# A change to a kernel

A Trainium2 kernel in raw Bass. Each change is traced through the code before it is run; then its result is given, and at the end why.

## The inputs

From the reference program:

~~~python
kernel_name = 'mk_adj_resnorm_d2_adj_r2_2b12ed'
_drawn_inputs = setup_inputs
def setup_inputs(seed: int=0):
    np.random.seed(seed)
    _w = jnp.asarray
    def _rec_inputs():
        import jax
        import jax.numpy as jnp
        _gk = jax.random.key(seed)
        x = -0.000929 + 1 * jax.random.normal(jax.random.fold_in(_gk, 1), (2048, 128), jnp.float32)
        _w = (1.0 + jnp.arange(2048, dtype=jnp.float32)) ** (-0.5)
        _w = _w / _w.mean()
        _pij = jnp.clip(0.000976562 * _w[:, None] * _w[None, :], 0.0, 1.0)
        _a = jax.random.uniform(jax.random.fold_in(_gk, 2), (2048, 2048)) < _pij
        _a = jnp.logical_or(_a, jnp.eye(2048, dtype=bool))
        _af = _a.astype(jnp.float32)
        _af = _af * jax.random.uniform(jax.random.fold_in(_gk, 3), (2048, 2048), jnp.float32, 0.05, 1)
        adj = _af
        return (x, adj)
    x, adj = _rec_inputs()
    def _L0_gnn_setup():
        import jax, jax.numpy as jnp
        import numpy as np
        N = 4096
        D = 128
        key = jax.random.key(seed)
        kx, ka, kw1, kw2 = jax.random.split(key, 4)
        x = jax.random.normal(kx, (N, D), dtype=jnp.float32)
        A = jax.random.uniform(ka, (N, N), dtype=jnp.float32)
        s = 0.05
        W1 = jax.random.normal(kw1, (D, D), dtype=jnp.float32) * s
        b1 = jnp.zeros((D,), dtype=jnp.float32)
        W2 = jax.random.normal(kw2, (D, D), dtype=jnp.float32) * s
        b2 = jnp.zeros((D,), dtype=jnp.float32)
        return {'x': x, 'A': A, 'W1': W1, 'b1': b1, 'W2': W2, 'b2': b2}
    _L0_gnn_all = _L0_gnn_setup()
    _L0_gnn_in = {k: v for k, v in _L0_gnn_all.items() if k in ('W1', 'b1', 'W2', 'b2')}
    del _L0_gnn_all
    def _L1_gnn_setup():
        import jax, jax.numpy as jnp
        import numpy as np
        N = 4096
        F_IN = 128
        FILTERS = 128
        EDGE_PROB = 0.004
        key = jax.random.key(seed)
        k_x, k_a, k_w1, k_w2, k_w3 = jax.random.split(key, 5)
        x = jax.random.normal(k_x, (N, F_IN), dtype=jnp.float32)
        A = (jax.random.uniform(k_a, (N, N)) < EDGE_PROB).astype(jnp.float32)
        scale = 1.0 / np.sqrt(F_IN)
        W1 = jax.random.normal(k_w1, (F_IN, FILTERS), dtype=jnp.float32) * scale
        W2 = jax.random.normal(k_w2, (F_IN, FILTERS), dtype=jnp.float32) * scale
        W3 = jax.random.normal(k_w3, (F_IN, FILTERS), dtype=jnp.float32) * scale
        return {'x': x, 'A': A, 'W1': W1, 'W2': W2, 'W3': W3}
    _L1_gnn_all = _L1_gnn_setup()
    _L1_gnn_in = {k: v for k, v in _L1_gnn_all.items() if k in ('W1', 'W2', 'W3')}
    del _L1_gnn_all
    return {'x': x, 'adj': adj, 'L0_gnn_W1': _L0_gnn_in['W1'], 'L0_gnn_b1': _L0_gnn_in['b1'], 'L0_gnn_W2': _L0_gnn_in['W2'], 'L0_gnn_b2': _L0_gnn_in['b2'], 'L1_gnn_W1': _L1_gnn_in['W1'], 'L1_gnn_W2': _L1_gnn_in['W2'], 'L1_gnn_W3': _L1_gnn_in['W3']}
def setup_inputs(seed=0):
    import zlib
    import numpy as np
    out = dict(_drawn_inputs(seed))
    spreads = {'L0_gnn_b1': (0.0, 0.1), 'L0_gnn_b2': (0.0, 0.1)}
    factors = {}
    for name, (base, spread) in spreads.items():
        noise = np.random.default_rng([zlib.crc32(name.encode()), seed]).standard_normal(out[name].shape)
        drawn = base * np.exp(spread * noise) if base else spread * noise
        out[name] = jnp.asarray(drawn.astype(out[name].dtype))
    for name, factor in factors.items():
        out[name] = (out[name] * factor).astype(out[name].dtype)
    return out
~~~

## The kernel

This version passes the check below. Lines that stand in the diff are not repeated here, as marked.

~~~python
from contextlib import ExitStack
import concourse.bass as bass
from concourse import mybir
P = 128
N = 2048
D = 128
TILES = N // P
CHUNK = 512
CHUNKS = N // CHUNK
TPC = CHUNK // P
GROUPS = 4
STREAMED = TILES // GROUPS - 1
BLOCKS = GROUPS * STREAMED
RING = 4
HOPS = 5
NORMED = (1, 4)
# ... lines 17 to 24 stand in the diff
F32 = mybir.dt.float32
F32R = mybir.dt.float32r
ALU = mybir.AluOpType
ACT = mybir.ActivationFunctionType
# ... lines 29 to 43 stand in the diff
             for hop in LIFTS for c in range(CHUNKS)}
    steps = []
    for at, step in enumerate(order):
        steps.append(step)
        if at in after:
# ... lines 49 to 75 stand in the diff
    return [(hop, c) for later in range(OVERHANG + RING) for hop, c in posts(n, later) if hop in NORMED
            and later == (norm_plan(hop, c)[part] if at is None else norm_plan(hop, c)[part][at])]
# ... lines 78 to 84 stand in the diff
            at = place[0]
            size = 4
            for n in shape[1:]:
                size *= n
            place[0] += (size + 31) // 32 * 32
            return nc.alloc_sbuf_tensor_at(name, shape, dt, offset=at)
        def psum(name, shape, dt=F32):
            return ctx.enter_context(nc.psum_tensor(name, shape, dt))
# ... lines 93 to 98 stand in the diff
        ring_high = sb("ring_high", [P, RING, CHUNK], F32R)
        ring_low = sb("ring_low", [P, RING, CHUNK], F32R)
        operand_high = sb("operand_high", [P, 2, TILES, D], F32R)
        operand_low = sb("operand_low", [P, 2, TILES, D], F32R)
        nodes = sb("nodes", [P, TILES, D])
        chunk_t = sb("chunk_t", [P, CHUNK])
        par = sb("par", [P, PARAMS])
        lift_high = sb("lift_high", [P, len(LIFTS), D], F32R)
        lift_raw = nc.alloc_sbuf_tensor_at("lift_raw", [P, len(LIFTS), D], F32, offset=place[0])
        lift_low = sb("lift_low", [P, len(LIFTS), D], F32R)
        ident = sb("ident", [P, P])
# ... lines 110 to 116 stand in the diff
        filters = psum("filters", [P, CHUNKS, CHUNK])
        pair = psum("pair", [P, 2, CHUNK])
        turned = psum("turned", [P, TPC, D])
# ... lines 120 to 126 stand in the diff
        warm_ready = sem("warm_ready")
        ident_zero = sem("ident_zero")
        ident_ready = sem("ident_ready")
        high_ready = sem("high_ready")
        low_ready = sem("low_ready")
        high_used = sem("high_used")
        low_used = sem("low_used")
        resident_high_ready = sem("resident_high_ready")
        resident_low_ready = sem("resident_low_ready")
        lift_high_ready = sem("lift_high_ready")
        lift_low_ready = sem("lift_low_ready")
        chunk_summed = sem("chunk_summed")
        chunk_evacuated = sem("chunk_evacuated")
        post_multiplied = sem("post_multiplied")
        operand_high_ready = sem("operand_high_ready")
        operand_low_ready = sem("operand_low_ready")
# ... lines 143 to 149 stand in the diff
        shift_ready = sem("shift_ready")
        normalised = sem("normalised")
        last_normalised = sem("last_normalised")
        out_stored = sem("out_stored")
        block = ctx.enter_context(nc.Block())
        half_tiles = TPC // HALVES
        last_hop_groups = [slice(c * TPC, (c + 1) * TPC) for c in range(CHUNKS - 1)]
        last_hop_groups += [slice(t, t + half_tiles) for t in range(TILES - TPC, TILES, half_tiles)]
        last_banks = [weighted, turned]
        halves = [slice(h * half_tiles, (h + 1) * half_tiles) for h in range(HALVES)]
        whole_groups = len(NORMED) * CHUNKS - 1
        def sums_of(hop, c):
            if hop in (0, 1, 4):
                return filters[:, c, :]
            if hop == 2:
                return filters[:, 3, :] if c == 2 else pair[:, c % 3, :]
            return pair[:, (c + 1) % 2, :]
        def operands(hop, c):
            return len(X_GROUPS) + hop * CHUNKS + c + 1
        def residuals(hop, c):
            return NORMED.index(hop) * CHUNKS + c + 1
# ... lines 171 to 177 stand in the diff
                return resident_in[c][j]
            return adj_in[c][j * STREAMED + (i if alone(c, k) else 0)]
# ... lines 180 to 189 stand in the diff
                j, i = k // (STREAMED + 1), k % (STREAMED + 1)
                if i == STREAMED:
                    sp.dma_start(resident_raw[:, c, j, :], a_t[c, :, k, :]).then_inc(arrival(c, k), 16)
                elif alone(c, k):
                    sp.dma_start(adj[:, c, j * STREAMED + i, :], a_t[c, :, k, :]).then_inc(arrival(c, k), 16)
# ... lines 195 to 219 stand in the diff
                    sp.wait_ge(normalised, (CHUNKS + n + 1) * TPC)
                else:
                    sp.wait_ge(last_normalised, n - CHUNKS + 2)
                sp.dma_start(out_rows[:, tiles, :], nodes[:, tiles, :]).then_inc(out_stored, 16)
            sp.wait_ge(out_stored, 16 * len(last_hop_groups))
        @block.gpsimd
        def _(pool):
            nc.gpsimd.memset(ident[:], 0.0).then_inc(ident_zero, 1)
            pool.wait_ge(ident_zero, 1)
            nc.gpsimd.affine_select(out=ident[:], in_=ident[:], compare_op=ALU.not_equal, fill=1.0, base=0,
                                    pattern=[[-1, P]], channel_multiplier=1).then_inc(ident_ready, 1)
            nc.gpsimd.memset(exponent[:], -0.5).then_inc(exponent_ready, 1)
            pool.wait_ge(exponent_ready, 1)
            for m in range((whole_groups + 1) * HALVES):
                n, half = m // HALVES, m % HALVES
                part = halves[half]
                if n:
                    pool.wait_ge(normalised, (n - 1) * TPC + (half + 1) * half_tiles)
# ... lines 238 to 252 stand in the diff
                elif hop == 2:
                    pe.wait_ge(residual_added, CHUNKS)
            def post(hop, c):
                pe.wait_ge(chunk_evacuated, hop * CHUNKS + c + 1)
                if (hop, c) == (1, 0):
                    pe.wait_ge(ident_ready, 1)
                elif (hop, c) == (3, 0):
                    pe.wait_ge(layer_1_in, 16)
                elif (hop, c) == (0, 0):
                    pe.wait_ge(layer_0_in, 16)
                bank_free(hop, c)
                for t in range(TPC):
                    tile = chunk_t[:, t * P:(t + 1) * P]
                    if hop in (0, 3):
                        w = V3 if hop else W2
                        last = nc.tensor.matmul(weighted[:, t, :], tile, par[:, w:w + D], start=True, stop=True)
                    else:
                        last = nc.tensor.transpose(turned[:, t, :], tile, ident[:])
                last.then_inc(post_multiplied, 1)
# ... lines 272 to 286 stand in the diff
                else:
                    a_high, a_low = resident_high[:, c, j, :], resident_low[:, c, j, :]
                    if hop == 0:
                        pe.wait_ge(resident_high_ready, residents(c, k))
                nc.tensor.matmul(bank, y_low, a_high, start=first, stop=False)
                used = nc.tensor.matmul(bank, y_high, a_high, start=False, stop=False)
                if i < STREAMED:
                    used.then_inc(high_used, 1)
                    pe.wait_ge(low_ready, n + 1)
                elif hop == 0:
                    pe.wait_ge(resident_low_ready, residents(c, k))
                used = nc.tensor.matmul(bank, y_high, a_low, start=False, stop=last)
                if i < STREAMED:
                    used.then_inc(low_used, 1)
                if k == TILES - 1:
                    used.then_inc(chunk_summed, 1)
            def warm():
                nc.tensor.matmul(turned[:, 0, :], chunk_t[:, 0:P], chunk_t[:, 0:P], start=True, stop=True)
            pe.wait_ge(warm_ready, 1)
# ... lines 306 to 321 stand in the diff
                if at < FIRST:
                    warm()
            pe.wait_ge(residual_added, residuals(HOPS - 1, CHUNKS - 2))
            for half in range(HALVES):
                bank = last_banks[half]
                tiles = last_hop_groups[CHUNKS - 1 + half]
                nc.tensor.matmul(bank[:, 0:half_tiles, :], ident[:], nodes[:, tiles, :], start=True, stop=False)
                pe.wait_ge(chunk_evacuated, HOPS * CHUNKS + half)
                for t in range(half_tiles):
                    k = half * half_tiles + t
                    last = nc.tensor.matmul(bank[:, t, :], chunk_t[:, k * P:(k + 1) * P], ident[:],
                                            start=False, stop=(t == half_tiles - 1))
                last.then_inc(post_multiplied, 1)
# ... lines 335 to 352 stand in the diff
                    nc.scalar.activation(chunk_t[:], sums_of(hop, c), ACT.Copy, scale=1.0 / 3.0
                                         ).then_inc(chunk_evacuated, 1)
            def operand_tiles(hop, c):
                part = slice(c * TPC, (c + 1) * TPC)
                if hop == 1:
                    act.wait_ge(normalised, (c + 1) * TPC)
                    source = nodes[:, part, :]
                else:
                    act.wait_ge(post_multiplied, hop * CHUNKS + c + 1)
                    source = turned[:] if hop == 2 else weighted[:]
# ... lines 363 to 376 stand in the diff
                    act.wait_ge(shift_ready, half_of(hop, c, t // half_tiles) + 1)
                nc.scalar.activation(tile, tile, ACT.Identity, bias=shift[:, t:t + 1], scale=rstd[:, t:t + 1]
                                     ).then_inc(normalised, 1)
            def visits(n):
                for hop, c in evacuations(n):
                    evacuate(hop, c)
                for hop, c in posts(n, 0):
                    if hop in (0, 2, 3):
                        operand_tiles(hop, c)
                for t in range(TPC):
                    for hop, c in norms(n, "apply", t):
                        norm_apply(hop, c, t)
                for hop, c in norms(n, "high"):
                    if hop == 1:
                        operand_tiles(hop, c)
# ... lines 392 to 405 stand in the diff
                        act.wait_ge(high_used, n - RING + 1)
                        act.wait_ge(low_ready, n - RING + 1)
                    if k == WIDE:
                        act.wait_ge(chunk_summed, hop * CHUNKS + c + 1)
                        source = sums_of(hop, c)
                    else:
                        if hop == 0:
                            act.wait_ge(arrival(c, k), 16)
                        source = adj[:, c, j * STREAMED + i, :]
                    nc.scalar.activation(ring_high[:, n % RING, :], source, ACT.Copy).then_inc(high_ready, 1)
                    n += 1
                elif hop == 0:
                    act.wait_ge(arrival(c, k), 16)
                    nc.scalar.activation(resident_high[:, c, j, :], resident_raw[:, c, j, :], ACT.Copy
                                         ).then_inc(resident_high_ready, 1)
            for n in range(ITEMS, ITEMS + OVERHANG):
                visits(n)
            act.wait_ge(chunk_summed, HOPS * CHUNKS)
            act.wait_ge(post_multiplied, HOPS * CHUNKS - 1)
            for half in range(HALVES):
                part = slice(half * half_tiles * P, (half + 1) * half_tiles * P)
                nc.scalar.activation(chunk_t[:, part], filters[:, CHUNKS - 1, part], ACT.Copy, scale=1.0 / 3.0
                                     ).then_inc(chunk_evacuated, 1)
        @block.vector
        def _(dve):
# ... lines 431 to 437 stand in the diff
                for t in range(half_tiles):
                    last = nc.vector.bn_stats(stats[:, half * half_tiles + t, :], rows[:, t, :])
                last.then_inc(stats_ready, 1)
            def norm_moments(hop, c, half):
# ... lines 442 to 460 stand in the diff
                high, low = operand_high[:, (hop + 1) % 2, part, :], operand_low[:, (hop + 1) % 2, part, :]
# ... lines 462 to 477 stand in the diff
                        residual(hop, c)
                for hop, c in posts(n, 1):
                    if hop in (0, 2, 3):
                        operand_tiles(hop, c)
                for half in range(HALVES):
                    for hop, c in norms(n, "stats", half):
                        first = c * TPC + half * half_tiles
                        dve.wait_ge(residual_added, residuals(hop, c))
# ... lines 486 to 505 stand in the diff
                        dve.wait_ge(low_used, n - RING + 1)
                    dve.wait_ge(high_ready, n + 1)
                    source = sums_of(hop, c) if k == WIDE else adj[:, c, j * STREAMED + i, :]
                    nc.vector.tensor_tensor(ring_low[:, n % RING, :], source, ring_high[:, n % RING, :].bitcast(F32),
                                            ALU.subtract).then_inc(low_ready, 1)
                    n += 1
                elif hop == 0:
                    dve.wait_ge(resident_high_ready, residents(c, k))
                    nc.vector.tensor_tensor(resident_low[:, c, j, :], resident_raw[:, c, j, :],
                                            resident_high[:, c, j, :].bitcast(F32), ALU.subtract
                                            ).then_inc(resident_low_ready, 1)
            for n in range(ITEMS, ITEMS + OVERHANG):
                visits(n)
            hop, c = HOPS - 1, CHUNKS - 1
            for half in range(HALVES):
                dve.wait_ge(post_multiplied, HOPS * CHUNKS + half)
                norm_stats(hop, c, half, last_banks[half])
                norm_moments(hop, c, half)
            for half in range(HALVES):
                first = c * TPC + half * half_tiles
                dve.wait_ge(rstd_ready, half_of(hop, c, half) + 1)
                for t in range(half_tiles):
                    at = half * half_tiles + t
                    last = nc.vector.tensor_scalar(nodes[:, first + t, :], last_banks[half][:, t, :],
                                                   moments[:, at, 0:1], rstd[:, at:at + 1], ALU.subtract, ALU.mult)
                last.then_inc(last_normalised, 1)
def kernel(x, adj, L0_gnn_W1, L0_gnn_b1, L0_gnn_W2, L0_gnn_b2, L1_gnn_W1, L1_gnn_W2, L1_gnn_W3):
    import numpy as np
    import concourse.bacc as bacc
    from concourse.bass_utils import run_bass_kernel_spmd
# ... lines 536 to 545 stand in the diff
    ins = [nc.dram_tensor(name, a.shape, F32, kind="ExternalInput").ap() for name, a in arrays.items()]
    out_rows = nc.dram_tensor("out_rows", (P, TILES, D), F32, kind="ExternalOutput").ap()
    graph_layers(nc, *ins, out_rows)
    r = run_bass_kernel_spmd(nc, [arrays], core_ids=[0])
    return np.asarray(r.results[0]["out_rows"]).transpose(1, 0, 2).reshape(N, D)
~~~

## The check

Each version is built for the chip and then run in the instruction-level simulator with its race detector on. The run must end, and the outputs must be finite and agree with the reference within bounds. A version can fail by a data race, a semaphore race, a deadlock, NaN or inf, wrong values, a read of memory that it has not written, or a refusal by the build. The simulator fills memory that was never written with NaN and refuses most reads of bytes that still belong to an earlier tile.

## Change 1, to the kernel above

~~~diff
--- before.py
+++ after.py
@@ -17,8 +17,11 @@
 HALVES = 2
 EPS = 1e-5
 WIDE = TILES
-LIFTS = {0: 0, 2: 1, 3: 2}
+LIFTS = {2: 0, 3: 1}
 X_GROUPS = ((0, 1), (1, 4), (4, 8), (8, 12), (12, 16))
+X_LOADED = (0, 0, 3, 8, 16)
+X_MULTIPLIED = (0, 0, 3, 10, 18)
+X_SPLIT = (0, 1, 7, 15, 23)
 WARM = 9
 FIRST = 3
 IN_FLIGHT = 16
@@ -29,15 +32,20 @@
 W2, B1, B2 = 0, D, D + 1
 V3 = B2 + 1
 PARAMS = V3 + D
-TURNS = {1: ((0, 12), (1, 4), (0, 4), (1, 12)),
-         2: ((0, 8), (1, 8), (0, 4), (1, 4), (0, 4), (1, 4))}
+def streamed(k):
+    return k % (STREAMED + 1) != STREAMED
+def resident_first(tiles):
+    return sorted(tiles, key=lambda k: streamed(k) or k == TILES - 1)
+ALL = range(TILES)
+TURNS = {0: [(c, range(g, g + TPC)) for g in range(0, TILES, TPC) for c in (0, 1)] + [(2, ALL), (3, ALL)],
+         1: [(0, ALL), (1, resident_first(ALL)), (2, resident_first(ALL)), (3, resident_first(ALL))],
+         2: [(0, resident_first(range(0, 8))), (1, resident_first(range(0, 8))), (0, range(8, 12)), (1, range(8, 12)),
+             (0, range(12, 16)), (1, range(12, 16)), (2, ALL), (3, ALL)]}
 WIDE_AFTER = {(2, 0): 9, (2, 1): 11}
 def tile_order(hop):
-    order, done = [], [0] * CHUNKS
-    for c, count in TURNS.get(hop, ((0, TILES), (1, TILES))) + ((2, TILES), (3, TILES)):
-        order += [(hop, c, done[c] + t) for t in range(count)]
-        done[c] += count
-    return order
+    return [(hop, c, k) for c, tiles in TURNS.get(hop, [(c, ALL) for c in range(CHUNKS)]) for k in tiles]
+def first_of(hop, c):
+    return next(k for _, chunk, k in tile_order(hop) if chunk == c)
 def all_steps():
     order = [step for hop in range(HOPS) for step in tile_order(hop)]
     after = {order.index((hop, c, TILES - 1)) + WIDE_AFTER.get((hop, c), 5): (hop, c, WIDE)
@@ -49,27 +57,21 @@
             steps.append(after[at])
     return steps
 STEPS = all_steps()
-def streamed(k):
-    return k % (STREAMED + 1) != STREAMED
 def end_of(hop, c):
     return STEPS.index((hop, c, TILES - 1)) + 1
 def post_step(hop, c):
-    if hop == 0:
-        return STEPS.index((hop, c, WIDE)) + 4
-    return end_of(hop, c) + (8 if (hop, c) == (2, 1) else 4)
+    return end_of(hop, c) + (8 if (hop, c) in ((0, 1), (2, 1)) else 4)
 BEFORE = [0]
 for _, _, _k in STEPS:
     BEFORE.append(BEFORE[-1] + streamed(_k))
 ITEMS = BEFORE[-1]
-CLOSE = {"stats": (1, 3), "moments": (2, 4), "apply": (4, 5, 7, 8), "high": 9, "low": 10}
-WIDELY = {"stats": (2, 6), "moments": (4, 8), "apply": (7, 8, 10, 11), "high": 12, "low": 14}
+CLOSE = {"stats": (1, 3), "moments": (2, 4), "shift": (4, 6), "apply": (5, 6, 7, 8), "high": 9, "low": 10}
+WIDELY = {"stats": (2, 6), "moments": (4, 8), "shift": (6, 10), "apply": (7, 8, 11, 12), "high": 13, "low": 15}
 OVERHANG = 12
-LIFT_PARTS = {(0, 1, 0): 1, (1, 2, 0): 2}
-def item_of(hop, c):
-    return BEFORE[STEPS.index((hop, c, WIDE))]
+LIFT_STEP = (1, 2, 0)
 def evacuations(n):
-    return [(hop, c) for hop in range(HOPS) for c in range(CHUNKS) if (hop, c) != (HOPS - 1, CHUNKS - 1)
-            and (item_of(hop, c) + 1 if hop == 0 else BEFORE[end_of(hop, c)]) + RING == n]
+    return [(hop, c) for hop in range(HOPS) for c in range(CHUNKS)
+            if (hop, c) != (HOPS - 1, CHUNKS - 1) and BEFORE[end_of(hop, c)] + RING == n]
 def norm_plan(hop, c):
     return CLOSE if hop == HOPS - 1 or c == CHUNKS - 1 else WIDELY
 def norms(n, part, at=None):
@@ -78,7 +80,7 @@
 def posts(n, later):
     return [(hop, c) for hop in range(HOPS) for c in range(CHUNKS)
             if (hop, c) != (HOPS - 1, CHUNKS - 1) and BEFORE[post_step(hop, c)] + RING + later == n]
-def graph_layers(nc: bass.Bass, a_t, x_rows, params, lifts, out_rows):
+def graph_layers(nc: bass.Bass, a_t, lead_in, x_rows, params, lifts, out_rows):
     with ExitStack() as ctx:
         place = [1152]
         def sb(name, shape, dt=F32):
@@ -93,6 +95,8 @@
         def sem(name):
             return ctx.enter_context(nc.semaphore(name))
         adj = sb("adj", [P, CHUNKS, BLOCKS, CHUNK])
+        lead_blocks = range(BLOCKS - 5, BLOCKS)
+        lead = nc.alloc_sbuf_tensor_at("lead", [P, 1 + TILES, D], F32, offset=place[0] - len(lead_blocks) * CHUNK * 4)
         resident_high = sb("resident_high", [P, CHUNKS, GROUPS, CHUNK], F32R)
         resident_raw = nc.alloc_sbuf_tensor_at("resident_raw", [P, CHUNKS, GROUPS, CHUNK], F32, offset=place[0])
         resident_low = sb("resident_low", [P, CHUNKS, GROUPS, CHUNK], F32R)
@@ -110,7 +114,6 @@
         stats = sb("stats", [P, TPC, 6])
         moments = sb("moments", [P, TPC, 2])
         variance = sb("variance", [P, TPC])
-        neg_mean = sb("neg_mean", [P, TPC])
         exponent = sb("exponent", [P, TPC])
         rstd = sb("rstd", [P, TPC])
         shift = sb("shift", [P, TPC])
@@ -120,7 +123,9 @@
         weighted = psum("weighted", [P, TPC, D])
         adj_in = [[sem(f"adj_in{c}_{n}") for n in range(BLOCKS)] for c in range(CHUNKS)]
         resident_in = [[sem(f"resident_in{c}_{j}") for j in range(GROUPS)] for c in range(CHUNKS)]
-        x_in = [sem(f"x_in{g}") for g in range(len(X_GROUPS))]
+        lead_sems = [sem(f"lead_in{g}") for g in range(len(X_GROUPS))]
+        first_multiplied = sem("first_multiplied")
+        x_in = sem("x_in")
         layer_0_in = sem("layer_0_in")
         lifts_in = sem("lifts_in")
         layer_1_in = sem("layer_1_in")
@@ -143,7 +148,6 @@
         residual_added = sem("residual_added")
         stats_ready = sem("stats_ready")
         moments_ready = sem("moments_ready")
-        mean_ready = sem("mean_ready")
         variance_ready = sem("variance_ready")
         exponent_ready = sem("exponent_ready")
         rstd_ready = sem("rstd_ready")
@@ -171,7 +175,7 @@
         def half_of(hop, c, half):
             return (residuals(hop, c) - 1) * HALVES + half
         def alone(c, k):
-            return c == 0
+            return c < 2
         def arrival(c, k):
             j, i = k // (STREAMED + 1), k % (STREAMED + 1)
             if i == STREAMED:
@@ -180,10 +184,8 @@
         def residents(c, k):
             order = tile_order(0)
             return sum(not streamed(tile) for _, _, tile in order[:order.index((0, c, k)) + 1])
-        def sets(hop):
-            return 1 if hop == 0 else 2
-        def lift_set(n):
-            return slice(0, 1) if n == 1 else slice(1, len(LIFTS))
+        def x_bank(g):
+            return turned if g % 2 else weighted
         @block.sync
         def _(sp):
             def load(c, k):
@@ -195,25 +197,26 @@
                 elif i == 0:
                     group = slice(j * STREAMED, (j + 1) * STREAMED)
                     sp.dma_start(adj[:, c, group, :], a_t[c, :, k:k + STREAMED, :]).then_inc(arrival(c, k), 16)
-            def load_x(g):
-                part = slice(*X_GROUPS[g])
-                sp.dma_start(nodes[:, part, :], x_rows[:, part, :]).then_inc(x_in[g], 16)
-            load_x(0)
-            load_x(1)
+            def load_lead(g):
+                first, last = X_GROUPS[g]
+                part = slice(first + (g > 0), last + 1)
+                sp.dma_start(lead[:, part, :], lead_in[:, part, :]).then_inc(lead_sems[g], 16)
             tiles = [(c, k) for hop, c, k in tile_order(0)]
             for n, (c, k) in enumerate(tiles):
+                for g, tile in enumerate(X_LOADED):
+                    if tile == n:
+                        load_lead(g)
+                if n == 20:
+                    sp.dma_start(par[:, W2:V3], params[:, W2:V3]).then_inc(layer_0_in, 16)
                 if n < FIRST:
                     continue
-                for g, (first, _) in enumerate(X_GROUPS):
-                    if g > 1 and (c, k) == (0, first):
-                        load_x(g)
                 if n >= IN_FLIGHT:
                     sp.wait_ge(arrival(*tiles[n - IN_FLIGHT]), 16)
+                if c == CHUNKS - 1 and k // (STREAMED + 1) * STREAMED + k % (STREAMED + 1) == lead_blocks[0]:
+                    sp.wait_ge(first_multiplied, len(X_GROUPS))
                 load(c, k)
-                if n == TILES - TPC:
-                    sp.dma_start(lift_raw[:, lift_set(1), :], lifts[:, lift_set(1), :]).then_inc(lifts_in, 16)
-                    sp.dma_start(par[:, W2:V3], params[:, W2:V3]).then_inc(layer_0_in, 16)
-            sp.dma_start(lift_raw[:, lift_set(2), :], lifts[:, lift_set(2), :]).then_inc(lifts_in, 16)
+            sp.dma_start(nodes[:], x_rows[:]).then_inc(x_in, 16)
+            sp.dma_start(lift_raw[:], lifts[:]).then_inc(lifts_in, 16)
             sp.dma_start(par[:, V3:], params[:, V3:]).then_inc(layer_1_in, 16)
             for n, tiles in enumerate(last_hop_groups):
                 if n < CHUNKS - 1:
@@ -238,15 +241,21 @@
                 pool.wait_ge(variance_ready, m + 1)
                 nc.gpsimd.tensor_tensor(rstd[:, part], variance[:, part], exponent[:, part], ALU.pow
                                         ).then_inc(rstd_ready, 1)
-                if n < whole_groups:
-                    pool.wait_ge(rstd_ready, m + 1)
-                    pool.wait_ge(mean_ready, m + 1)
-                    nc.gpsimd.tensor_tensor(shift[:, part], neg_mean[:, part], rstd[:, part], ALU.mult
-                                            ).then_inc(shift_ready, 1)
         @block.tensor
         def _(pe):
+            def first_products(g):
+                pe.wait_ge(lead_sems[g], 16)
+                if g >= 2:
+                    pe.wait_ge(operand_low_ready, g - 1)
+                first, last = X_GROUPS[g]
+                for t in range(first, last):
+                    done = nc.tensor.matmul(x_bank(g)[:, t - first, :], lead[:, 1 + t, :], lead[:, 0, :],
+                                            start=True, stop=True)
+                done.then_inc(first_multiplied, 1)
             def bank_free(hop, c):
-                if hop in (0, 2, 3) and c > 0:
+                if hop == 0 and c == 0:
+                    pe.wait_ge(operand_low_ready, len(X_GROUPS))
+                elif hop in (0, 2, 3) and c > 0:
                     pe.wait_ge(operand_low_ready, operands(hop, c - 1))
                 elif hop in NORMED and c > 0:
                     pe.wait_ge(residual_added, residuals(hop, c - 1))
@@ -272,15 +281,15 @@
             def tile_products(hop, c, k, n):
                 j, i = k // (STREAMED + 1), k % (STREAMED + 1)
                 if k == WIDE:
-                    bank = filters[:, c, :] if hop else pair[:, c % 2, :]
+                    bank = filters[:, c, :]
                     y_high, y_low = lift_high[:, LIFTS[hop], :], lift_low[:, LIFTS[hop], :]
-                    first, last = hop < 3, hop == 0
-                    if c == 0 and hop < 3:
-                        pe.wait_ge(lift_low_ready, sets(hop))
+                    first, last = hop == 2, False
+                    if (hop, c) == (2, 0):
+                        pe.wait_ge(lift_low_ready, 1)
                 else:
                     bank = sums_of(hop, c)
                     y_high, y_low = operand_high[:, hop % 2, k, :], operand_low[:, hop % 2, k, :]
-                    first, last = k == 0 and hop != 4, k == TILES - 1
+                    first, last = k == first_of(hop, c) and hop != 4, k == TILES - 1
                 if i < STREAMED:
                     a_high, a_low = ring_high[:, n % RING, :], ring_low[:, n % RING, :]
                     pe.wait_ge(high_ready, n + 1)
@@ -306,16 +315,21 @@
             for _ in range(WARM):
                 warm()
             n = 0
+            known = [0] * HOPS
             for at, (hop, c, k) in enumerate(STEPS):
                 for h in range(HOPS):
                     for chunk in range(CHUNKS):
                         if (h, chunk) != (HOPS - 1, CHUNKS - 1) and post_step(h, chunk) == at:
                             post(h, chunk)
+                for g, step in enumerate(X_MULTIPLIED):
+                    if at == step:
+                        first_products(g)
                 if hop == 0 and c == 0:
                     for g, (first, _) in enumerate(X_GROUPS):
                         if first == k:
                             pe.wait_ge(operand_low_ready, g + 1)
-                elif c == 0 and k % TPC == 0 and k != WIDE:
+                elif k != WIDE and k // TPC >= known[hop]:
+                    known[hop] = k // TPC + 1
                     pe.wait_ge(operand_low_ready, operands(hop - 1, k // TPC))
                 tile_products(hop, c, k, n)
                 n += streamed(k)
@@ -335,18 +349,15 @@
         @block.scalar
         def _(act):
             def evacuate(hop, c):
-                if hop == 0:
-                    act.wait_ge(low_used, item_of(hop, c) + 1)
-                else:
-                    act.wait_ge(chunk_summed, hop * CHUNKS + c + 1)
+                act.wait_ge(chunk_summed, hop * CHUNKS + c + 1)
                 if hop or c:
                     act.wait_ge(post_multiplied, hop * CHUNKS + c)
                 if hop < 2:
                     if (hop, c) == (0, 0):
                         act.wait_ge(layer_0_in, 16)
                     b = B2 if hop else B1
-                    source = sums_of(hop, c) if hop else pair[:, c % 2, :]
-                    nc.scalar.activation(chunk_t[:], source, ACT.Relu, bias=par[:, b:b + 1]).then_inc(chunk_evacuated, 1)
+                    nc.scalar.activation(chunk_t[:], sums_of(hop, c), ACT.Relu, bias=par[:, b:b + 1]
+                                         ).then_inc(chunk_evacuated, 1)
                 elif hop < 4:
                     nc.scalar.activation(chunk_t[:], sums_of(hop, c), ACT.Copy).then_inc(chunk_evacuated, 1)
                 else:
@@ -363,14 +374,10 @@
                 nc.scalar.activation(operand_high[:, (hop + 1) % 2, part, :], source, ACT.Copy
                                      ).then_inc(operand_high_ready, 1)
             def x_tiles(g):
-                part = slice(*X_GROUPS[g])
-                act.wait_ge(x_in[g], 16)
-                nc.scalar.activation(operand_high[:, 0, part, :], nodes[:, part, :], ACT.Copy
+                first, last = X_GROUPS[g]
+                act.wait_ge(first_multiplied, g + 1)
+                nc.scalar.activation(operand_high[:, 0, first:last, :], x_bank(g)[:, 0:last - first, :], ACT.Copy
                                      ).then_inc(operand_high_ready, 1)
-            def lift_part(n):
-                act.wait_ge(lifts_in, 16 * n)
-                nc.scalar.activation(lift_high[:, lift_set(n), :], lift_raw[:, lift_set(n), :], ACT.Copy
-                                     ).then_inc(lift_high_ready, 1)
             def norm_apply(hop, c, t):
                 tile = nodes[:, c * TPC + t, :]
                 if t % half_tiles == 0:
@@ -392,14 +399,14 @@
             for k in range(FIRST):
                 act.dma_start(adj[:, 0, k, :], a_t[0, :, k, :]).then_inc(adj_in[0][k], 16)
             n = 0
-            for hop, c, k in STEPS:
+            for at, (hop, c, k) in enumerate(STEPS):
                 j, i = k // (STREAMED + 1), k % (STREAMED + 1)
-                if hop == 0 and c == 0:
-                    for g, (first, _) in enumerate(X_GROUPS):
-                        if first == k:
-                            x_tiles(g)
-                if (hop, c, k) in LIFT_PARTS:
-                    lift_part(LIFT_PARTS[hop, c, k])
+                for g, step in enumerate(X_SPLIT):
+                    if at == step:
+                        x_tiles(g)
+                if (hop, c, k) == LIFT_STEP:
+                    act.wait_ge(lifts_in, 16)
+                    nc.scalar.activation(lift_high[:], lift_raw[:], ACT.Copy).then_inc(lift_high_ready, 1)
                 if i < STREAMED:
                     visits(n)
                     if n >= RING:
@@ -431,7 +438,9 @@
             def residual(hop, c):
                 group = nodes[:, c * TPC:(c + 1) * TPC, :]
                 dve.wait_ge(post_multiplied, hop * CHUNKS + c + 1)
-                if (hop, c) == (4, 0):
+                if (hop, c) == (1, 0):
+                    dve.wait_ge(x_in, 16)
+                elif (hop, c) == (4, 0):
                     dve.wait_ge(normalised, CHUNKS * TPC)
                 nc.vector.tensor_tensor(group, turned[:], group, ALU.add).then_inc(residual_added, 1)
             def norm_stats(hop, c, half, rows):
@@ -442,19 +451,23 @@
                 m = half_of(hop, c, half)
                 part = halves[half]
                 dve.wait_ge(stats_ready, m + 1)
+                if m >= HALVES:
+                    dve.wait_ge(shift_ready, m - HALVES + 1)
                 for t in range(half_tiles):
                     t += half * half_tiles
                     last = nc.vector.bn_aggr(moments[:, t, :], stats[:, t, :])
                 last.then_inc(moments_ready, 1)
                 dve.wait_ge(moments_ready, m + 1)
-                if m >= HALVES:
-                    dve.wait_ge(shift_ready, m - HALVES + 1)
                 nc.vector.tensor_scalar(variance[:, part], moments[:, part, 1], EPS, None, ALU.add
                                         ).then_inc(variance_ready, 1)
-            def norm_mean(half):
+            def norm_shift(hop, c, half):
+                m = half_of(hop, c, half)
                 part = halves[half]
-                nc.vector.tensor_scalar(neg_mean[:, part], moments[:, part, 0], -1.0, None, ALU.mult
-                                        ).then_inc(mean_ready, 1)
+                dve.wait_ge(rstd_ready, m + 1)
+                if m >= HALVES:
+                    dve.wait_ge(normalised, (m // HALVES - 1) * TPC + (half + 1) * half_tiles)
+                nc.vector.scalar_tensor_tensor(shift[:, part], moments[:, part, 0], -1.0, rstd[:, part],
+                                               ALU.mult, ALU.mult).then_inc(shift_ready, 1)
             def operand_tiles(hop, c):
                 part = slice(c * TPC, (c + 1) * TPC)
                 dve.wait_ge(operand_high_ready, operands(hop, c))
@@ -462,16 +475,11 @@
                 source = {1: nodes[:, part, :], 2: turned[:]}.get(hop, weighted[:])
                 nc.vector.tensor_tensor(low, source, high.bitcast(F32), ALU.subtract).then_inc(operand_low_ready, 1)
             def x_tiles(g):
-                part = slice(*X_GROUPS[g])
+                first, last = X_GROUPS[g]
                 dve.wait_ge(operand_high_ready, g + 1)
-                nc.vector.tensor_tensor(operand_low[:, 0, part, :], nodes[:, part, :],
-                                        operand_high[:, 0, part, :].bitcast(F32), ALU.subtract
+                nc.vector.tensor_tensor(operand_low[:, 0, first:last, :], x_bank(g)[:, 0:last - first, :],
+                                        operand_high[:, 0, first:last, :].bitcast(F32), ALU.subtract
                                         ).then_inc(operand_low_ready, 1)
-            def lift_part(n):
-                dve.wait_ge(lift_high_ready, n)
-                nc.vector.tensor_tensor(lift_low[:, lift_set(n), :], lift_raw[:, lift_set(n), :],
-                                        lift_high[:, lift_set(n), :].bitcast(F32), ALU.subtract
-                                        ).then_inc(lift_low_ready, 1)
             def visits(n):
                 for hop, c in posts(n, 0):
                     if hop in NORMED:
@@ -486,20 +494,22 @@
                         norm_stats(hop, c, half, nodes[:, first:first + half_tiles, :])
                     for hop, c in norms(n, "moments", half):
                         norm_moments(hop, c, half)
-                        norm_mean(half)
+                    for hop, c in norms(n, "shift", half):
+                        norm_shift(hop, c, half)
                 for hop, c in norms(n, "low"):
                     if hop == 1:
                         operand_tiles(hop, c)
             nc.vector.memset(chunk_t[:, 0:P], 0.0).then_inc(warm_ready, 1)
             n = 0
-            for hop, c, k in STEPS:
+            for at, (hop, c, k) in enumerate(STEPS):
                 j, i = k // (STREAMED + 1), k % (STREAMED + 1)
-                if hop == 0 and c == 0:
-                    for g, (first, _) in enumerate(X_GROUPS):
-                        if first == k:
-                            x_tiles(g)
-                if (hop, c, k) in LIFT_PARTS:
-                    lift_part(LIFT_PARTS[hop, c, k])
+                for g, step in enumerate(X_SPLIT):
+                    if at == step:
+                        x_tiles(g)
+                if (hop, c, k) == LIFT_STEP:
+                    dve.wait_ge(lift_high_ready, 1)
+                    nc.vector.tensor_tensor(lift_low[:], lift_raw[:], lift_high[:].bitcast(F32), ALU.subtract
+                                            ).then_inc(lift_low_ready, 1)
                 if i < STREAMED:
                     visits(n)
                     if n >= RING:
@@ -536,10 +546,11 @@
     x, adj = np.asarray(x), np.asarray(adj)
     arrays = {
         "a_t": adj.reshape(CHUNKS, CHUNK, TILES, P).transpose(0, 3, 2, 1),
+        "lead_in": np.concatenate([np.asarray(L0_gnn_W1)[:, None, :], x.T.reshape(D, TILES, P)], axis=1),
         "x_rows": x.reshape(TILES, P, D).transpose(1, 0, 2),
         "params": np.concatenate([np.asarray(L0_gnn_W2), np.asarray(L0_gnn_b1)[:, None],
                                   np.asarray(L0_gnn_b2)[:, None], np.asarray(L1_gnn_W3)], axis=1),
-        "lifts": np.stack([np.asarray(L0_gnn_W1), np.asarray(L1_gnn_W1), np.asarray(L1_gnn_W2)], axis=1),
+        "lifts": np.stack([np.asarray(L1_gnn_W1), np.asarray(L1_gnn_W2)], axis=1),
     }
     arrays = {name: np.ascontiguousarray(a) for name, a in arrays.items()}
     nc = bacc.Bacc("TRN2", target_bir_lowering=False, num_devices=1, dynamic_dma_scratch_size=1024)
~~~

### Trace

1. The hunks in order.
   - Constants: `LIFTS` loses hop 0; `X_LOADED`, `X_MULTIPLIED`, `X_SPLIT` are added.
   - Order: `TURNS` and `tile_order` are rewritten and `first_of` is added; hop 0 alternates chunks 0 and 1.
   - Plans: `post_step`, `CLOSE`, `WIDELY` and `evacuations` change; a "shift" part is added.
   - Signature: `lead_in` is added.
   - SBUF: `lead` is placed over the tail of `adj`; `neg_mean` goes.
   - Semaphores: `lead_sems`, `first_multiplied` and a single `x_in` are added; `mean_ready` goes.
   - Helpers: `alone` becomes `c < 2`; `x_bank` picks `turned` or `weighted`.
   - Sync: lead loads and a wait on `first_multiplied` are added; `nodes` is loaded late.
   - Pool: the shift multiply goes.
   - PE: `first_products`, `bank_free`, the wide step, `first` and the `known` waits change.
   - Scalar: evacuation, `x_tiles` and the lift split change.
   - Vector: `x_in` wait, moments, `norm_shift`, `x_tiles` and the lift split change.
   - Host: `lead_in` is built and `lifts` shrinks to two.

2. Shape of `lead`. `adj` is `[P, 4, 12, 512]` fp32, 98304 bytes per partition, a multiple of 32, so `place[0]` is its exact end. `lead_blocks = range(7, 12)`, and the offset is 5 * 2048 = 10240 bytes below the end, which is the start of block 7 of chunk 3. `lead` holds 17 * 128 * 4 = 8704 bytes, so it covers blocks 7, 8, 9, 10 and the first 512 bytes of block 11. Block 7 holds lead slots 0 to 3 (slot 0 is W1) and block 8 holds slots 4 to 7. The size fits.

3. Who writes `lead` before its reads? g=0 loads slots 0 and 1; g=1, `(1, 4)`, loads 2 to 4; g=2 loads 5 to 8; g=3 loads 9 to 12; g=4 loads 13 to 16. `first_products(g)` waits `lead_sems[g] >= 16` and reads slots `1 + t` of that group plus slot 0. Slot 0 arrived with g=0, for which PE waited earlier. Every read is of written bytes.

4. Are the products right and their banks free? `lead[:, 1+t, :]` is a tile of x transposed and `lead[:, 0, :]` is W1, so each output is rows of x times W1. A group of at most four tiles fills at most 512 fp32, one bank. g=2 reuses `weighted` after `operand_low_ready >= 1`, g=3 reuses `turned` after 2, g=4 reuses `weighted` after 3. DVE's low subtraction also waits for the scalar copy through `operand_high_ready`, so both readers are finished. `post(0, 0)` waits for 5. The second group's start flag clears only bits, and none of these tiles accumulates. These accesses close.

5. Can the early schedule deadlock? Hop 0 steps are (0,0..3), (1,0..3), (0,4..7), and so on. At step 8 PE needs `operand_low_ready >= 3`; scalar and vector split g=2 at step 7, which needs `first_multiplied >= 3`, made by PE at step 3. At step 16 g=3 is needed; its split is at step 15 and its product at step 10. At step 24 g=4 is needed; split at 23, product at 18. The ring lets the scalar engine lead PE by four items, and each product comes five steps before its split. At step 18 the product needs low 3, from step 7. PE at step 10 needs items whose producers sit before split 15, and at step 18 items before split 23. No cycle appears.

6. Does the reuse of the `lead` bytes by `adj` wait for PE? The wait is `if c == CHUNKS - 1 and k // (STREAMED + 1) * STREAMED + k % (STREAMED + 1) == lead_blocks[0]`. For chunk 3: k=7 gives 3+3=6, k=8 gives 6+0=6, k=9 gives 6+1=7, k=10 gives 8. It is true only at k=9.
   `load(3, k)` is not one DMA per tile. `alone(3, k)` is false, so the branch `elif i == 0` runs: `group = slice(j * STREAMED, (j + 1) * STREAMED)`. At k=8, j=2 and the group is blocks 6, 7, 8, all written by the single DMA issued at k=8. At k=9, i=1 and `load` issues nothing.
   So the DMA that overwrites blocks 7 and 8 is issued one trip before the wait. The wait covers only the group at k=12 (blocks 9 to 11).

7. Is that DMA ordered behind PE some other way? Its list position is n = 32 + 16 + 8 = 56. Before it Sync executes `sp.wait_ge(arrival(*tiles[n - IN_FLIGHT]), 16)` for entries up to n=40, in chunk 2. Those semaphores are raised by adjacency DMAs only, and the loads before n=56 carry no engine wait. Nothing in this chain follows `first_multiplied`. PE's reads of slots 0 to 7 in g=0 to g=4 (slot 0 is read by every group, the last at step 18) are therefore unordered with the write.
   In time the products would probably be long finished, but no semaphore says so.

8. Later `nodes` load: it is issued after all adjacency loads, and the first reader `residual(1, 0)` waits `x_in >= 16`. The first PE and DVE accesses to x now go through `lead` and PSUM. This closes. `lift_raw` is fully written before `lifts_in >= 16`, the only wait of that value.

9. New vector operation: `scalar_tensor_tensor` computes (mean * -1) * rstd, all SBUF. It waits `rstd_ready >= m + 1`, and for reuse of `shift` it waits `normalised`, for example 2 at m=2 and 4 at m=3. `norm_moments` waits `shift_ready >= m - 1` before it rewrites the half's means. The Pool's next `rstd` write for that half waits `normalised`, which follows the shift. The removed `mean_ready` wait goes with its producer. This closes.

10. Resident-first order: the starting flag now uses `first_of(hop, c)`. In hop 1 chunk 1 that is k=3, so the start is at k=3 and `last` remains at k=15, which the sort keeps last. `known` waits for each newly reached operand group, and hop 1 chunk 0 visits all four in order; hop 2 reaches groups 0 and 1 first, then 2 and 3. This closes.

11. Weighing: the fault in steps 6 and 7 is present on every schedule as a missing order, since the wait stands after the grouped DMA. Values would likely remain right in time, but the race detector looks at order. No earlier failure was found. The forecast is a data race between the DMA into chunk 3 blocks 6 to 8 and the accesses to `lead`.

Verdict before the run: it fails with a data race (chance of passing: 10 in 100).

### Result

The version failed with a data race.

~~~text
PsumBankConflict: PSUM bank conflict (core 0): PE WRITE(turned) and the earlier Activation READ(turned) both use PSUM bank 6, partitions 0-31, and nothing orders them: the earlier instruction is Activation instruction #6 and engine PE is only synchronized with Activation instructions through #5.
Prior Instruction I-1953 : ACT Activation wait:S[first_multiplied]>=2 out=[dt.float32r@operand_high_56_set+128:[[4096, 128], [1, 384]]] in=[dt.float32@turned_set:[[512, 128], [1, 384]], 0, 1, 0] func=ActivationFunctionType.Copy  update:S[operand_high_ready]++1
Current Instruction I-267 :  PE Matmult out=[dt.float32@turned_set:[[512, 128], [1, 128]]] in=[dt.float32@chunk_t_59_set:[[512, 128], [1, 128]], dt.float32@chunk_t_59_set:[[512, 128], [1, 128]]] start_tensor_calc=True stop_tensor_calc=True tile_size=(128, 128) tile_position=(0, 0) 
~~~

## Trying a fix

PE writes `turned` through the matmul of `chunk_t` by itself in `warm()`. ACT reads 384 columns of `turned` after `first_multiplied` reaches 2: this is `x_tiles(1)`, three tiles. At step 0 PE runs `first_products(0)` and `first_products(1)`, then `tile_products`, then `warm()` under `if at < FIRST`. Only at step 1 does PE wait for `operand_low_ready` 2, so ACT #6 is unordered there; the warm product would also replace tile 0 of the group. The change put x products in `turned` through `x_bank` and left `warm` there. Warming needs a bank nobody else uses then: `pair`, which hop 0 gave up, serves for every call. Steps 6 and 7 found a second fault. Sync's wait stands at k=9, but the DMA for blocks 6 to 8 is issued at k=8, so the wait must move to that group's first tile.

~~~diff
--- before.py
+++ after.py
@@ -213,5 +213,5 @@
                 if n >= IN_FLIGHT:
                     sp.wait_ge(arrival(*tiles[n - IN_FLIGHT]), 16)
-                if c == CHUNKS - 1 and k // (STREAMED + 1) * STREAMED + k % (STREAMED + 1) == lead_blocks[0]:
+                if (c, k) == (CHUNKS - 1, lead_blocks[0] // STREAMED * (STREAMED + 1)):
                     sp.wait_ge(first_multiplied, len(X_GROUPS))
                 load(c, k)
@@ -311,5 +311,5 @@
                     used.then_inc(chunk_summed, 1)
             def warm():
-                nc.tensor.matmul(turned[:, 0, :], chunk_t[:, 0:P], chunk_t[:, 0:P], start=True, stop=True)
+                nc.tensor.matmul(pair[:, 0, 0:P], chunk_t[:, 0:P], chunk_t[:, 0:P], start=True, stop=True)
             pe.wait_ge(warm_ready, 1)
             for _ in range(WARM):
~~~

In hop 0 `pair` has no other printed user, and hop 2 starts its sums there with a start flag, after PE's warm products in queue order. The new condition gives 7 // 3 * 4 = 8, so `first_multiplied` reaches 5 before the first DMA over `lead`. PE makes the fifth at step 18 from loads already issued, so no deadlock appears. The main risk is another fault in the rewritten schedule that the early stop hid. Chance of passing: 80 in 100.

The patched version passed the check.

The run confirms that the patch as a whole passes, not on a chip. It cures the bank fault: the warm products keep their number and place and only write `pair`. The moved wait orders the k=8 DMA, and with it the k=12 one, after all reads of `lead`; what it gives up is the chance to issue the k=8 DMA before the last product. No run tested that hunk alone, so the fault there is not proven by a run.

## Why change 1 failed

The rule, from the message and the code: accesses of two engines to one PSUM bank in the same partitions must be ordered one way or the other. Here the warm product at step 0 comes after the x product in PE's queue, so it must also come after the read of that product. Before change 1 `turned` held no x product; its first live data came from a later post. On a chip the fault could give wrong values, as the warm product of zeros can replace the first tile. The Trainium skill's PSUM page makes simultaneous access to one bank and quadrant a hardware error.

The trace in hindsight. The forecast of a data race was right, but it was reached by another cause: steps 6 and 7 decided it on the `lead` bytes, while the run stopped at a PSUM bank.

Step 4 is false in "These accesses close". Its waits do order each later product after both readers, but it tests only the writes by products and the post, and never asks about the warm products that still run inside the loop.

Step 5 is false: "each product comes five steps before its split". The gap for g=2 is 7 - 3 = 4; only g=3 and g=4 have 5.

The fault in steps 6 and 7 stands in the code. The failing run stopped before it could show it, and the patched version, which moves the wait to k=8, passed with both hunks together. The runs leave it unsettled whether the check would have reported it.

To carry over. When a change puts live data in a PSUM bank that warm-up matmuls use as scratch, list every remaining dummy write to that bank, those inside loops too, and show that each comes either before the new data is written or, by a wait, after its last reader.
